# A change to a kernel

A Trainium2 kernel in raw Bass. Each change is traced through the code before it is run; then its result is given, and at the end why.

## The inputs

From the reference program:

~~~python
kernel_name = 'mk_adaln_ffn_d4_seqx_r8_fb1cd3'
~~~

The reference program's inputs, by name, type and shape:

~~~text
x: float32 [4, 256, 256]
fside_BxSxS_0: float32 [4, 256, 256]
cond_512: float32 [4, 64]
L0_cond_w: float32 [256]
L0_cond_u: float32 [256]
L0_ffn_w_gate: float32 [1024, 256]
L0_ffn_w_up: float32 [1024, 256]
L0_ffn_w_down: float32 [256, 1024]
L1_cond_w: float32 [256]
L1_cond_u: float32 [256]
L1_ffn_rw1: float32 [256, 128]
L1_ffn_rw2: float32 [128, 8]
L1_ffn_w1: float32 [8, 256, 1024]
L1_ffn_b1: float32 [8, 1024]
L1_ffn_w2: float32 [8, 1024, 256]
L1_ffn_b2: float32 [8, 256]
L2_cond_w: float32 [256]
L2_cond_u: float32 [256]
L2_ffn_wq_gate: int32 [704, 256]
L2_ffn_s_gate: float32 [704]
L2_ffn_wq_up: int32 [704, 256]
L2_ffn_s_up: float32 [704]
L2_ffn_wq_down: int32 [256, 704]
L2_ffn_s_down: float32 [256]
L3_cond_w: float32 [256]
L3_cond_u: float32 [256]
L3_ffn_ln_w: float32 [256]
L3_ffn_ln_b: float32 [256]
L3_ffn_W1: float32 [1024, 256]
L3_ffn_b1: float32 [1024]
L3_ffn_W2: float32 [256, 1024]
L3_ffn_b2: float32 [256]
~~~

## The kernel

This version passes the check below. Parts that the changes do not touch are left out, as marked.

~~~python
from contextlib import ExitStack
import concourse.bass as bass
from concourse import mybir
P = 128
ALU = mybir.AluOpType
ACT = mybir.ActivationFunctionType
F32 = mybir.dt.float32
BF16 = mybir.dt.bfloat16
I32 = mybir.dt.int32
I16 = mybir.dt.int16
U32 = mybir.dt.uint32
AX = mybir.AxisListType
MAGIC = 1.5 * 2.0 ** 23
def bass_adaln_ffn_stack(nc: bass.Bass, A, out: bass.AP):
    B, S, C = A["x_bsc"].shape[0], 256, 256
    NT = B * S
    T = NT // P
    KC = C // P
    L = 4
    H0 = 1024
    HC0 = H0 // P
    E = A["moe_w1"].shape[0]
    HI = A["moe_w1"].shape[2]
    IC = HI // P
    HC2 = A["q_gateT"].shape[1] // P
# ... lines 26 to 29 left out
    RING = 3
    TILES = (2 * NT + E) // P + E
    with ExitStack() as ctx:
        def sb(name, shape, dt=F32):
            return ctx.enter_context(nc.sbuf_tensor(name, shape, dt))
# ... lines 35 to 38 left out
        ek = sb("ek", [P, KC, NT])
        ekv = sb("ekv", [P, KC, NT])
        g = sb("g", [P, 2, KC, NT])
        y1 = sb("y1", [P, T, C])
        scr = sb("scr", [P, 7360])
        nf, nb, df, db, gv = (scr[:, i * NT:(i + 1) * NT] for i in range(5))
        decay = scr[:, 5 * NT:6 * NT + 1]
        template = scr[:, 6 * NT + 8:7 * NT + 9]
        ratio = sb("ratio", [P, 2, KC, NT])
        yT = sb("yT", [P, KC, NT])
        big = sb("big", [P, 16384])
        small = sb("small", [P, 1200])
        wu = sb("wu", [P, 2, L, KC])
        ew = sb("ew", [P, L, KC])
        cond = sb("cond", [P, B, A["cond"].shape[1]])
        tf = sb("tf", [P, 4, B])
        identf = sb("identf", [P, P])
        identb = sb("identb", [P, P], BF16)
        pick = sb("pick", [P, P], BF16)
        onesf = sb("onesf", [P, P])
        magic = sb("magic", [P, 2])
        w3T = sb("w3T", [P, 2, KC * H3], BF16)
        ps = [ctx.enter_context(nc.psum_tensor(f"bank{i}", [P, 512], F32)) for i in range(8)]
        wgu = big[:, 0:4096].rearrange("p (m k h) -> p m k h", m=2, k=KC)
        wd = big[:, 4096:6144].rearrange("p (c n) -> p c n", c=HC0)
        wgu_t = big[:, 6144:8192].bitcast(BF16).rearrange("p (m k h) -> p m k h", m=2, k=KC)
        wd_t = big[:, 8192:9216].bitcast(BF16).rearrange("p (c n) -> p c n", c=HC0)
        z = big[:, 9216:13312].rearrange("p (t h) -> p t h", t=4)
# ... lines 67 to 73 stand in the diff
        r0 = [big[:, 13312:14336], big[:, 14336:15360], yT[:, 0], yT[:, 0]]
        swept = [(df, db, nf, nb), (yT[:, 0], yT[:, 1], big[:, 11264:12288], big[:, 12288:13312])]
        swept += [swept[0], swept[0]]
        gv0 = [gv, big[:, 15360:16384], gv, gv]
        decay0 = [decay, big[:, 9216:9216 + NT + 1], decay, decay]
        silu0 = big[:, 15360:16384].rearrange("p (b n) -> p b n", b=2)
        W2_AT = KC * HI
        EW = W2_AT + IC * C
        hT = [yT[:, k].rearrange("p (c t) -> p c t", c=IC) for k in range(2)]
        W1_AT = RING * EW + NT
        b1r = big[0:E, W1_AT:W1_AT + HI]
        b1s = big[:, W1_AT + W2_AT:W1_AT + W2_AT + IC * TILES].rearrange("p (c j) -> p c j", c=IC)
        w1c = [w3T[:].rearrange("p m n -> p (m n)").bitcast(F32), big[:, W1_AT:W1_AT + W2_AT], y1[:].rearrange("p t c -> p (t c)")]
        gcT = big[0:2 * E, RING * EW:RING * EW + NT]
        yr = [y1[:], g[:, 0].rearrange("p k (a c) -> p (k a) c", c=C)]
        qgu = scr[:, 0:3072].rearrange("p (m k h) -> p m k h", m=2, k=KC)
        qd = scr[:, 3072:4608].rearrange("p (c n) -> p c n", c=HC2)
        sdrow = scr[:, 4608:4864]
# ... lines 92 to 112 left out
        w3nat = [ek[:].rearrange("p k t -> p (k t)"), ekv[:].rearrange("p k t -> p (k t)")]
        w3q = v[:].rearrange("p k t -> p (k t)").bitcast(BF16).rearrange("p (m n) -> p m n", m=2)
# ... lines 115 to 127 left out
        xg = sb("xg", [P, 3, C])
        ygT = sb("ygT", [P, 2, KC, P])
        nident = ygT[:, 0, 0]
        yo = sb("yo", [P, 2, C])
        squares0 = [xg[:, j // 2].bitcast(BF16)[:, (j % 2) * C:(j % 2 + 1) * C] for j in range(6)] + \
# ... lines 133 to 139 stand in the diff
        cand = small[:, 256:320].rearrange("p (t e) -> p t e", t=T)
        mask = small[:, 320:448].rearrange("p (t k e) -> p t k e", t=T, k=2)
        nmask = small[:, 448:576].rearrange("p (t k e) -> p t k e", t=T, k=2)
        top = small[:, 576:592].rearrange("p (k t) -> p k t", k=2)
        idx = small[:, 592:608].rearrange("p (k t) -> p k t", k=2)
        act_e = small[:, 608:624].rearrange("p (k e) -> p k e", k=2)
        iota_e = small[:, 624:632]
        iota99 = small[:, 632:640]
        rmax = small[:, 640:648]
        rsum = small[:, 648:656]
        gc = small[:, 656:784].rearrange("p (t m e) -> p t m e", t=T, m=2)
        tmp64 = small[:, 784:848].rearrange("p (t e) -> p t e", t=T)
        rt = sb("rt", [P, 6, T * E])
# ... lines 153 to 159 stand in the diff
        tbase = small[:, 88:96]
        iota_t = sb("iota_t", [P, TILES])
        tcmp = sb("tcmp", [P, TILES, E])
        ex3 = small[:, 864:1120].rearrange("p (k n) -> p k n", k=4)
        ex_w = [ex3, tcmp[:].rearrange("p t e -> p (t e)").rearrange("p (k n) -> p k n", k=3)]
        te_ = sb("te_", [P, 3, TILES])
        table = sb("table", [P, 2 * TILES + E], I32)
        crow = sb("crow", [P, E])
        crow_f = sb("crow_f", [P, 1])
        crow_i = sb("crow_i", [P, 1], U32)
        sgu = small[:, 848:860].rearrange("p (m c) -> p m c", m=2)
        st3 = small[:, 1120:1168].rearrange("p (t s) -> p t s", t=T)
# ... lines 172 to 187 stand in the diff
        ld_yr = [sem(f"ld_yr_{i}") for i in range(T)]
        block = ctx.enter_context(nc.Block())
        turns = ["x0"]
        for p in range(G):
            turns += [(p, c) for c in range(HC2)]
# ... lines 193 to 213 left out
        def transpose_w3(pe, te):
            pe.wait_ge(s["w3q"], 2)
            for b in range(4):
                bank = ps[b][:].bitcast(BF16)
                for j in range(8):
                    if b < 2:
                        src = w3q[:, 0, j * C + b * P:j * C + (b + 1) * P]
                    else:
                        c, k = 4 * (b - 2) + j // 2, j % 2
                        src = w3q[:, 1, k * H3:(k + 1) * H3].rearrange("p (i r) -> p r i", r=HC3)[:, c]
# ... lines 224 to 226 left out
        def _(sp):
# ... lines 228 to 230 left out
            sp.dma_start(v[:, 0], kT[:, 0]).then_inc(s["ld_v"], 16)
            sp.dma_start(v[:, 1], kT[:, 1]).then_inc(s["ld_v1"], 16)
            for m, n in enumerate(("gateT", "upT")):
                sp.dma_start(wgu[:, m], A[n].rearrange("(k p) h -> p k h", p=P)).then_inc(s["ld_wgu"], 16)
            sp.dma_start(wd, A["downT"].rearrange("(c p) n -> p c n", p=P)).then_inc(s["ld_wd"], 16)
            sp.dma_start(x[:], A["x_bsc"].rearrange("b (s p) c -> p (b s) c", p=P)).then_inc(s["ld_x"], 16)
            sp.dma_start(rw1[:], A["rw1"].rearrange("(k p) n -> p k n", p=P)).then_inc(s["ld_router"], 16)
            sp.dma_start(rw2[:], A["rw2"]).then_inc(s["ld_router"], 16)
# ... lines 239 to 246 stand in the diff
                if e == RING:
                    sp.wait_ge(s["table_ready"], 1)
                if e >= RING:
                    last = sp.value_load(table[0:1, 2 * TILES + e - RING:2 * TILES + e - RING + 1], min_val=1, max_val=TILES)
                    sp.wait_ge(s["ps2_ready"], last)
                at = (e % RING) * EW
                sp.dma_start(big[:, at:at + W2_AT].rearrange("p (k i) -> p k i", k=KC),
                             A["moe_w1"][e].rearrange("(k p) i -> p k i", p=P)).then_inc(s["ld_w"], 16)
# ... lines 255 to 263 left out
        def _(pool):
            gp = nc.gpsimd
            steps = [0]
            def link(ins):
                steps[0] += 1
                ins.then_inc(s["pool_step"], 1)
                pool.wait_ge(s["pool_step"], steps[0])
# ... lines 271 to 276 left out
            gp.memset(magic[:, 0:1], MAGIC)
            gp.memset(magic[:, 1:2], -MAGIC)
            gp.memset(pexp, -0.5)
            for w in (decay0[0], decay0[1], template):
                gp.memset(w[:, 0:NT + 1:S], 0.0)
# ... lines 282 to 288 stand in the diff
                             pattern=[[1, P]], channel_multiplier=-1)
            gp.memset(reset.rearrange("p (e t) -> p e t", t=T)[:, :, 0:1], 0.0).then_inc(s["iota_done"], 1)
            link(gp.affine_select(out=identf[:], in_=identf[:], compare_op=ALU.not_equal, fill=1.0, base=0,
                                  pattern=[[-1, P]], channel_multiplier=1))
# ... lines 293 to 317 stand in the diff
            pool.wait_ge(s["ld_l3rows"], 16 * 5)
            link(gp.tensor_copy(br, brf))
            link(gp.tensor_tensor(brf[64:P], brf[64:P], br[64:P], ALU.subtract))
            link(gp.tensor_copy(br[64:P], brf[64:P]))
# ... lines 322 to 336 stand in the diff
            for i in range(T):
                for k in range(2):
                    gp.indirect_dma_start(out=yr[k][:, i], out_offset=None, in_=YG,
                                          in_offset=bass.IndirectOffsetOnAxis(ap=posi[:, k, i:i + 1], axis=0))\
                      .then_inc(ld_yr[i], 16)
# ... lines 342 to 344 left out
        def _(act):
            sc = nc.scalar
            steps = [0]
            def link(ins):
                steps[0] += 1
                ins.then_inc(s["act_step"], 1)
                act.wait_ge(s["act_step"], steps[0])
# ... lines 352 to 373 left out
            def ternary(m):
                src = wgu[:, m] if m < 2 else wd
# ... lines 376 to 381 left out
            for b in range(B):
                ins = sc.activation(decay[:, b * S + 1:(b + 1) * S], tf[:, 2, b:b + 1].to_broadcast([P, S - 1]), ACT.Copy,
                                    scale=ew[:, 0, 0:1])
# ... lines 385 to 394 left out
            for m in range(3):
                src = wgu[:, m] if m < 2 else wd
# ... lines 397 to 421 left out
            for i in range(T):
                sc.activation(y0t[:, i], y0t[:, i], ACT.Identity, bias=magic[:, 0:1],
                              scale=kq[:, i:i + 1]).then_inc(s["q_magic"], 1)
            decay_of(3)
            def silu(i):
                for h in range(2):
# ... lines 428 to 431 left out
                    sc.activation(silu0[:, n % 2], ps[6 - 2 * (n % 2)][:], ACT.Silu,
                                  scale=fx[:, 0, i:i + 1]).then_inc(s["silu_ready"], 1)
# ... lines 434 to 438 left out
            def offset(i):
                act.wait_ge(s["scale2"], i // 2 + 1)
                sc.activation(z[:, i % 4], z[:, i % 4], ACT.Identity, bias=magic[:, 0:1],
                              scale=kq[:, i:i + 1]).then_inc(s["q2_magic"], 1)
# ... lines 443 to 474 left out
            for h in range(2):
                for k in range(KC):
                    act.wait_ge(s["y1_tr"], 2 * h + k + 1)
                    sc.activation(yT[:, k, h * 512:(h + 1) * 512], ps[4 + 2 * h + k][:], ACT.Copy).then_inc(s["yT_ready"], 1)
            for h in range(2):
                act.wait_ge(s["rh_ready"], h + 1)
                sc.activation(hrT[:, h * 512:(h + 1) * 512], ps[h][:], ACT.Gelu).then_inc(s["rh_gelu"], 1)
            act.wait_ge(s["lg_shift"], 1)
# ... lines 483 to 502 stand in the diff
                    act.wait_ge(s["ps1_ready"], 2 * (j - 1))
                sc.activation(ygT[:, j % 2].rearrange("p k t -> p (k t)"), ps[0][:, 0:C], ACT.Copy).then_inc(s["xt_copy"], 1)
            def gelu_tile(j):
                if j >= 2:
                    act.wait_ge(s["ps2_ready"], j - 1)
                for c in range(IC):
                    if c % 4 == 0:
                        act.wait_ge(s["ps1_ready"], 2 * j + c // 4 + 1)
                    ins = sc.activation(hT[j % 2][:, c], ps[1 + 2 * (j % 2) + c // 4][:, (c % 4) * P:(c % 4 + 1) * P], ACT.Gelu,
                                        bias=b1s[:, c, j:j + 1])
                    if c % 4 == 3:
                        ins.then_inc(s["h1_ready"], 1)
            def store_yo(j):
                act.wait_ge(s["ps2_ready"], j + 1)
                if j >= 2:
                    act.wait_ge(yg_stored[j % 2], 16 * (j // 2))
# ... lines 519 to 530 stand in the diff
                              A["w3b"].rearrange("(c p) k -> p c k", p=P)).then_inc(s["ld_w3"], 16)
            def load_l2():
                for m, n in enumerate(("q_gateT", "q_upT")):
                    act.dma_start(qgu[:, m].bitcast(I32), A[n].rearrange("(k p) h -> p k h", p=P)).then_inc(s["ld_l2"], 16)
                act.dma_start(qd.bitcast(I32), A["q_downT"].rearrange("(c p) n -> p c n", p=P)).then_inc(s["ld_l2"], 16)
            def load_rows():
                act.wait_ge(s["ratio_ready"], 4)
                for dst, n in ((sdrow, "s_down"), (lnw, "ln_w"), (lnb, "ln_b"), (brf[:, 0:H3], "b3a"), (brf[:, H3:H3 + C], "b3b")):
                    act.dma_start(dst, A[n].unsqueeze(0).to_broadcast([P, A[n].shape[0]])).then_inc(s["ld_l3rows"], 16)
# ... lines 540 to 556 stand in the diff
                sc.activation(w3T[:, 1, (b - 2) * 1024:(b - 1) * 1024], ps[b][:].bitcast(BF16), ACT.Copy).then_inc(s["w3_copy2"], 1)
            for b in range(2, 4):
                act.wait_ge(s["r3_tr"], b + 1)
                sc.activation(r3t[:, 2 * b:2 * b + 2].rearrange("p t c -> p (t c)"), ps[4 + b][:], ACT.Copy).then_inc(s["r3_copy2"], 1)
            def sigmoid_l2(p):
                act.wait_ge(s["xt2_tr"], p + 1)
                sc.activation(yT[:, :, 256 * p:256 * (p + 1)], bank_of(f"x{p}")[:].rearrange("p (k t) -> p k t", k=KC),
                              ACT.Sigmoid).then_inc(s["sig2"], 1)
# ... lines 565 to 569 left out
            def silu_l2(p, c):
# ... lines 571 to 574 left out
                sc.activation(silu2[n % 3], bank_of((p, c))[:, 0:256], ACT.Silu,
                              scale=sgu[:, 0, c:c + 1]).then_inc(s["silu2_ready"], 1)
# ... lines 577 to 633 left out
        def _(dve):
            ve = nc.vector
            steps = [0]
            def link(ins):
                steps[0] += 1
                ins.then_inc(s["dve_step"], 1)
                dve.wait_ge(s["dve_step"], steps[0])
# ... lines 641 to 658 left out
            def sweep(n, of_den, back=None):
# ... lines 660 to 669 left out
                src = (ek if of_den else ekv)[:, k]
                fwd, bwd = swept[n][0:2] if of_den else swept[n][2:4]
                if not back:
                    ve.tensor_tensor_scan(fwd, decay0[n][:, 0:NT], src, 0.0, ALU.mult, ALU.add).then_inc(s["swept"], 1)
# ... lines 674 to 683 left out
                ve.tensor_tensor(gv0[n], g[:, n // KC, n % KC], v[:, n % KC], ALU.mult).then_inc(s["gv0_ready"], 1)
# ... lines 685 to 695 left out
            def y0_of(n):
# ... lines 697 to 701 left out
                ins.then_inc(s["num_used"], 1)
                dve.wait_ge(s["num_used"], n + 1)
                dve.wait_ge(s["sx_ready"], B)
                yk = y0t[:, :, n * P:(n + 1) * P]
                ve.tensor_tensor(yk, yk, d.rearrange("p (t c) -> p t c", t=T), ALU.mult).then_inc(s["y0_ready"], 1)
            def rt1_of(n, b, src):
# ... lines 708 to 772 stand in the diff
            sweep(0, False)
            sweep(1, True)
            make_ekv(1)
            dve.wait_ge(s["wabs_sum"], 1)
            link(ve.tensor_scalar(wmean, ps[7][:, 0:3], 1.0 / (C * H0), 1e-5, ALU.mult, ALU.max))
            ve.reciprocal(wscale, wmean).then_inc(s["wscale_ready"], 1)
# ... lines 779 to 790 left out
            for h in range(2):
                ve.tensor_reduce(amax[:, 4 * h:4 * h + 4], y0t[:, 4 * h:4 * h + 4], AX.X, ALU.max,
                                 apply_absolute_value=True).then_inc(s["stat_max"], 1)
# ... lines 794 to 823 left out
            def amax_z(i):
                dve.wait_ge(s["z_ready"], 2 * i + 2)
                ve.tensor_reduce(amax[:, i:i + 1], z[:, i % 4], AX.X, ALU.max,
                                 apply_absolute_value=True).then_inc(s["amax2"], 1)
            def floor_n3(h):
                dve.wait_ge(s["den_ps"], 4 + h)
                ve.tensor_scalar(dc[1][:, h * 512:(h + 1) * 512], ps[3][:], 1e-8, None, ALU.max).then_inc(s["n3_taken"], 1)
# ... lines 831 to 891 left out
                ve.tensor_tensor(yb, yb, rt1[:, 2 * b:2 * b + 2], ALU.mult).then_inc(s["y1_ready"], 1)
# ... lines 893 to 899 left out
            ve.tensor_tensor(lg, l_ps, rmax.unsqueeze(2).to_broadcast([P, T, E]), ALU.subtract).then_inc(s["lg_shift"], 1)
# ... lines 901 to 914 left out
            ve.tensor_tensor(msum.rearrange("p (e t) -> p t e", t=T), mask[:, :, 0], mask[:, :, 1], ALU.add).then_inc(s["masks_ready"], 1)
# ... lines 916 to 924 left out
            link(ve.tensor_tensor(tbase, tend, nti, ALU.subtract))
            link(ve.tensor_scalar(tbase, tbase, float(P), None, ALU.mult))
            link(ve.scalar_tensor_tensor(slot, offs, 1.0, tbase.unsqueeze(2).to_broadcast([P, E, T]), ALU.add, ALU.add))
            for k in range(2):
# ... lines 929 to 934 stand in the diff
            link(ve.tensor_scalar(te_[:, 0], te_[:, 0], float(E - 1), None, ALU.min))
            link(ve.tensor_scalar(te_[:, 1], te_[:, 0], float(RING), -float(RING), ALU.is_ge, ALU.mult))
            link(ve.tensor_scalar(te_[:, 2], te_[:, 0], 2.0 * RING, -float(RING), ALU.is_ge, ALU.mult))
            link(ve.tensor_tensor(te_[:, 1], te_[:, 1], te_[:, 2], ALU.add))
# ... lines 939 to 946 stand in the diff
            gate, coef = gc[:, :, 1], gc[:, :, 0]
# ... lines 948 to 954 stand in the diff
                link(ve.tensor_tensor(nmask[:, :, k], nmask[:, :, k], top[:, k].unsqueeze(2).to_broadcast([P, T, E]), ALU.mult))
            link(ve.tensor_tensor(coef, nmask[:, :, 0], nmask[:, :, 1], ALU.add))
            ve.tensor_tensor(gate, gate, coef, ALU.add).then_inc(s["gate_ready"], 1)
            def block_scales(n=64, ex3=ex3):
                link(ve.tensor_scalar(ex3[:, 0, 0:n].bitcast(I32), ex3[:, 0, 0:n].bitcast(I32), 0x7F800000, None, ALU.bitwise_and))
# ... lines 960 to 1005 stand in the diff
            for b in range(2):
                dve.wait_ge(s["r3_tr"], b + 1)
                ve.tensor_copy(r3t[:, 2 * b:2 * b + 2].rearrange("p t c -> p (t c)"), ps[4 + b][:]).then_inc(s["r3_copy"], 1)
            dve.wait_ge(s["br_ready"], 1)
            ve.tensor_copy(b1t.rearrange("p (r i) -> p r i", r=HC3),
                           br[:, 0:H3].rearrange("p (i r) -> p r i", r=HC3)).then_inc(s["b1_ready"], 1)
# ... lines 1012 to 1015 left out
                ve.tensor_tensor(pair(x, p), pair(x, p), ps[bias_banks[p]][:], ALU.add).then_inc(s["bias_added"], 1)
# ... lines 1017 to 1020 left out
                    ve.scalar_tensor_tensor(x[:, i], yr[1][:, i], top[:, 1, i:i + 1], x[:, i], ALU.mult, ALU.add).then_inc(s["l1_done"], 1)
# ... lines 1022 to 1024 left out
                ve.tensor_tensor(yT[:, :, c], yT[:, :, c], ratio[:, 0, :, c], ALU.mult).then_inc(s["y2T_ready"], 1)
# ... lines 1026 to 1035 left out
                ve.tensor_tensor(pair(x, p), pair(x, p), ps[3][:], ALU.add).then_inc(s["x_l2"], 1)
# ... lines 1037 to 1040 left out
                ve.tensor_tensor(pair(res, p), y3[p % 2], pair(r3t, p), ALU.mult).then_inc(s["y3_ready"], 1)
# ... lines 1042 to 1048 left out
                ve.tensor_scalar(ss[:, 2 * p:2 * p + 2], mv3[:, 2 * p:2 * p + 2, 1], 1e-5, None, ALU.add).then_inc(s["var3"], 1)
# ... lines 1050 to 1098 left out
                ve.tensor_tensor(x[:, i], x[:, i], ob2, ALU.add).then_inc(s["x_done"], 1)
# ... lines 1100 to 1147 left out
        def _(pe):
            te = nc.tensor
            def add_up(bank, n, part, of_den, tiles):
# ... lines 1151 to 1160 left out
                for i in tiles:
                    at = i - tiles[0]
# ... lines 1163 to 1274 left out
            for h in range(2):
# ... lines 1276 to 1278 left out
                ins.then_inc(s["rh_ready"], 1)
            for i in range(T):
                pe.wait_ge(s["rh_gelu"], i // 4 + 1)
                ins = te.matmul(ps[2][:, i * E:(i + 1) * E], hrT[:, tile_cols(i)], rw2[:], start=True, stop=True)
            ins.then_inc(s["logits"], 1)
# ... lines 1284 to 1297 stand in the diff
                    pe.wait_ge(s["xt_copy"], j)
                for k in range(KC):
                    ins = te.transpose(ps[0][:, k * P:(k + 1) * P], xg[:, j % 3, k * P:(k + 1) * P], identf[:])
                ins.then_inc(s["xt_ready"], 1)
            def down_tile(j, at):
                pe.wait_ge(s["h1_ready"], 2 * j + 2)
                if j >= 2:
                    pe.wait_ge(s["yo_ready"], j - 1)
                for c in range(IC):
                    ins = te.matmul(ps[5 + 2 * (j % 2)][:, 0:C], hT[j % 2][:, c], big[:, bass.ds(at + (W2_AT + c * C), C)],
                                    start=(c == 0), stop=(c == IC - 1))
                ins.then_inc(s["ps2_ready"], 1)
# ... lines 1310 to 1316 stand in the diff
            for j in range(TILES):
                at = pe.value_load(table[0:1, j:j + 1], min_val=0, max_val=(RING - 1) * EW)
                pe.wait_ge(s["w1_ready"], j + 1)
                pe.wait_ge(s["xt_copy"], j + 1)
                if j >= 2:
                    pe.wait_ge(s["h1_ready"], 2 * (j - 1))
                for c in range(IC):
                    for k in range(KC):
                        ins = te.matmul(ps[1 + 2 * (j % 2) + c // 4][:, (c % 4) * P:(c % 4 + 1) * P],
                                        w1c[j % 3][:, k * HI + c * P:k * HI + (c + 1) * P], ygT[:, j % 2, k], start=(k == 0), stop=(k == KC - 1))
                    if c % 4 == 3:
                        ins.then_inc(s["ps1_ready"], 1)
                if j + 1 < TILES:
# ... lines 1330 to 1335 stand in the diff
            pe.wait_ge(s["ratio_ready"], 4)
            pe.wait_ge(s["yo_ready"], TILES)
            ratio_to_tokens(3, 4, s["r3_tr"])
            pe.wait_ge(s["w3_copy"], 2)
            pe.wait_ge(s["w3_copy2"], 2)
            pe.wait_ge(s["r3_copy"], 2)
# ... lines 1342 to 1347 stand in the diff
                    ins.then_inc(s["bias_ready"], 1)
            def x_to_channels(p):
                pe.wait_ge(s["l1_done"], 2 * p + 2)
                if freed(f"x{p}"):
                    of, count = freed(f"x{p}")
# ... lines 1353 to 1448 left out
def kernel(**inputs):
# ... lines 1450 to 1453 left out
    B, S, C = a["x"].shape
# ... lines 1455 to 1488 left out
    A = {n[3:]: nc.dram_tensor(n, w.shape, mybir.dt.from_np(w.dtype), kind="ExternalInput").ap()
# ... lines 1490 to 1494 left out
~~~

## The check

Each version is built for the chip and then run in the instruction-level simulator with its race detector on. The run must end, and the outputs must be finite and agree with the reference within bounds. A version can fail by a data race, a semaphore race, a deadlock, NaN or inf, wrong values, a read of memory that it has not written, or a refusal by the build. The simulator fills memory that was never written with NaN and refuses most reads of bytes that still belong to an earlier tile.

## Change 1, to the kernel above

~~~diff
--- before.py
+++ after.py
@@ -67,7 +67,6 @@
         q0T = big[:, 13312:14336].bitcast(BF16).rearrange("p (k t) -> p k t", k=KC)
         q2T = [big[:, w:w + 512].bitcast(BF16).rearrange("p (c t) -> p c t", c=HC0) for w in (14336, 14848)]
         squares = yT[:, 1, 0:512].bitcast(BF16)
-        den = [df, nf]
         y0t = ratio[:, 0].rearrange("p k t -> p (k t)").rearrange("p (t c) -> p t c", t=T)
         rt1 = ratio[:, 1].rearrange("p k t -> p (k t)").rearrange("p (t c) -> p t c", t=T)
         dc = [w3T[:, k].bitcast(F32) for k in range(2)]
@@ -133,7 +132,7 @@
                    [yo[:, 0].bitcast(BF16)[:, j * C:(j + 1) * C] for j in range(2)]
         zeros = sb("zeros", [P, C])
         tri = sb("tri", [P, P])
-        XG = nc.dram_tensor("slot_rows", (TILES * P, C), F32, kind="Internal").ap()
+        Y1 = nc.dram_tensor("token_rows", (1 + NT, C), F32, kind="Internal").ap()
         YG = nc.dram_tensor("slot_outputs", (TILES * P, C), F32, kind="Internal").ap()
         lg = small[:, 128:192].rearrange("p (t e) -> p t e", t=T)
         pr = small[:, 192:256].rearrange("p (t e) -> p t e", t=T)
@@ -153,7 +152,15 @@
         msum, incl, offs, slot, reset, ctiles = (rt[:, i] for i in range(6))
         posf = small[:, 96:112].rearrange("p (k t) -> p k t", k=2)
         posi = sb("posi", [P, 2, T], U32)
-        iota_p = sb("iota_p", [P, 1])
+        iota_p = sb("iota_p", [P, 2])
+        iota_r = sb("iota_r", [P, P], BF16)
+        iota_i = sb("iota_i", [P, 2, T], BF16)
+        slot_of = sb("slot_of", [P, 3, 2 * T])
+        in_slot = yT[:, 0].bitcast(BF16).rearrange("p (n q) -> p n q", n=2 * T)
+        in_tile = yT[:, 1, 0:T * TILES].bitcast(BF16).rearrange("p (n j) -> p n j", n=2 * T)
+        holds = yT[:, 1, 256:256 + T * 2 * TILES].bitcast(BF16).rearrange("p (n m j) -> p n m j", n=2 * T, m=2)
+        rowf = sb("rowf", [P, 2, TILES])
+        rowi = sb("rowi", [P, TILES], U32)
         of_tile = sb("of_tile", [P, TILES])
         nti = small[:, 72:80]
         tend = small[:, 80:88]
@@ -172,16 +179,15 @@
         mv3 = small[:, 1168:1184].rearrange("p (t s) -> p t s", t=T)
         pexp = small[:, 1184:1192]
         hrT = db
-        NAMES = """zeroed zero_fill ld_sgu ld_v ld_small ld_w ld_w3 ld_cb y1_ready y1_tr cum_ready pos_ready
-            table_ready crow_ready scattered xt_ready xt_copy h1_ready ld_b2
+        NAMES = """zeroed ld_sgu ld_v ld_small ld_w ld_w3 ld_cb y1_ready y1_tr cum_ready pos_ready
+            table_ready crow_ready xt_ready xt_copy h1_ready ld_b2
             yo_ready ld_v1 ld_wgu ld_wd ld_x ld_router ld_l2 ld_l3rows consts iota_done
             act_step dve_step pool_step tf_sum tf_ready tf2_ready decay_ready sx_ready ek_raw ek_ready ekv_ready clamped euk_ready
-            den_ready den_sum num_sum scanned inv_ready gv_ready gv_used ratio_ready gv0_ready swept den_ps num_ps dc_ready n3_taken r0_ready num_used wabs wabs_sum wscale_ready w_ternary y0_ready
+            ratio_ready gv0_ready swept den_ps num_ps dc_ready n3_taken r0_ready num_used wabs wabs_sum wscale_ready w_ternary y0_ready
             stat_sq stat_max stat_tok pow_ready scale_ready q_magic q_tr qT_ready gu_ready
             silu_ready z_ready sq2 amax2 rms2_in rms2_pow scale2 q2_magic q2_tr q2T_ready
-            down_ready x_l0 sig1 yT_ready rh_ready rh_gelu logits lg_shift lg_exp masks_ready             gate_ready gcT_tr gcT_ready ps1_ready ps2_ready bias_ready l1_done w3exp
-            w3q w3t w3_copy l2_int xt2_tr sig2 y2T_ready gu2_ready silu2_ready h2_ready down2 x_l2             r3_tr r3_copy sig3 y3_ready var3 pow3 hq3 hq3_tr hq3T u3_ready a3_ready g3_ready q3_ready
-            q3_tr q3T_ready d3_ready ob_ready x_done stored w3_copy2 r3_copy2 bias_added br_ready b1_ready ld_b1 b1_turned b1s_ready w1_ready""".split()
+            down_ready x_l0 sig1 yT_ready rh_ready rh_gelu logits lg_shift lg_exp masks_ready             gate_ready gcT_tr gcT_ready ps1_ready ps2_ready bias_ready l1_done             w3q w3t w3_copy l2_int xt2_tr sig2 y2T_ready gu2_ready silu2_ready h2_ready down2 x_l2             r3_tr r3_copy sig3 y3_ready var3 pow3 hq3 hq3_tr hq3T u3_ready a3_ready g3_ready q3_ready
+            q3_tr q3T_ready d3_ready ob_ready x_done stored w3_copy2 r3_copy2 bias_added br_ready b1_ready ld_b1 b1_turned b1s_ready w1_ready y1_stored a_ready b_ready rows_ps rows_ready ek_free zero_row""".split()
         s = {n: sem(n) for n in NAMES}
         ld_xg = [sem(f"ld_xg_{i}") for i in range(3)]
         yg_stored = [sem(f"yg_stored_{i}") for i in range(2)]
@@ -239,8 +245,7 @@
             sp.dma_start(cb[E:2 * E, :], A["moe_b2"]).then_inc(s["ld_b2"], 16)
             sp.dma_start(sgu, A["s_gu"]).then_inc(s["ld_sgu"], 16)
             sp.wait_ge(s["zeroed"], 1)
-            sp.dma_start(XG.rearrange("(n p) c -> p n c", p=P),
-                         zeros[:].unsqueeze(1).to_broadcast([P, TILES, C])).then_inc(s["zero_fill"], 16)
+            sp.dma_start(Y1[0:1, :], zeros[0:1, :]).then_inc(s["zero_row"], 16)
             sp.wait_ge(s["x_l0"], T)
             sp.dma_start(b1r, A["moe_b1"]).then_inc(s["ld_b1"], 16)
             for e in range(E):
@@ -282,7 +287,13 @@
             link(gp.iota(cand[:, 0, :].bitcast(I32), pattern=[[1, E]], base=0, channel_multiplier=0))
             gp.tensor_copy(iota_e, cand[:, 0, :].bitcast(I32))
             link(gp.iota(crow_i[:].bitcast(I32), pattern=[[0, 1]], base=0, channel_multiplier=1))
-            gp.tensor_copy(iota_p[:], crow_i[:].bitcast(I32))
+            gp.tensor_copy(iota_p[:, 0:1], crow_i[:].bitcast(I32))
+            link(gp.iota(rowi[:, 0:1].bitcast(I32), pattern=[[0, 1]], base=1, channel_multiplier=1))
+            gp.tensor_copy(iota_p[:, 1:2], rowi[:, 0:1].bitcast(I32))
+            link(gp.iota(xg[:, 0, 0:P].bitcast(I32), pattern=[[1, P]], base=0, channel_multiplier=0))
+            gp.tensor_copy(iota_r[:], xg[:, 0, 0:P].bitcast(I32))
+            link(gp.iota(xg[:, 1, 0:2 * T].bitcast(I32), pattern=[[0, 2], [1, T]], base=0, channel_multiplier=0))
+            gp.tensor_copy(iota_i[:], xg[:, 1, 0:2 * T].bitcast(I32).rearrange("p (k t) -> p k t", k=2))
             link(gp.iota(table[:, 0:TILES], pattern=[[1, TILES]], base=0, channel_multiplier=0))
             gp.tensor_copy(iota_t[:], table[:, 0:TILES])
             gp.affine_select(out=tri[:], in_=tri[:], compare_op=ALU.is_gt, fill=0.0, base=0,
@@ -293,25 +304,24 @@
             gp.affine_select(out=nident, in_=nident, compare_op=ALU.not_equal, fill=-1.0, base=0,
                              pattern=[[-1, P]], channel_multiplier=1)
             gp.tensor_copy(identb[:], identf[:]).then_inc(s["consts"], 1)
-            def make_g(n):
-                l, k = (n // KC) % 2, n % KC
-                pool.wait_ge(s["euk_ready"], n + 1)
-                link(gp.tensor_tensor(g[:, l, k], g[:, l, k], ek[:, k], ALU.subtract))
-                gp.tensor_tensor(gv, g[:, l, k], v[:, k], ALU.mult).then_inc(s["gv_ready"], 1)
             def power(i, src_sem, n, dst, src, dst_sem):
                 pool.wait_ge(src_sem, n)
                 gp.tensor_tensor(dst, src, pexp[:, 0:dst.shape[1]], ALU.pow).then_inc(dst_sem, 1)
             power(0, s["stat_tok"], 1, r_, ss, s["pow_ready"])
             for q in range(T // 2):
                 power(q, s["rms2_in"], q + 1, r_[:, 2 * q:2 * q + 2], ss[:, 2 * q:2 * q + 2], s["rms2_pow"])
-            make_g(4)
-            pool.wait_ge(s["pos_ready"], 1)
-            pool.wait_ge(s["y1_ready"], T // 2)
-            pool.wait_ge(s["zero_fill"], 16)
-            for i in range(T):
-                for k in range(2):
-                    gp.indirect_dma_start(out=XG, out_offset=bass.IndirectOffsetOnAxis(ap=posi[:, k, i:i + 1], axis=0),
-                                          in_=y1[:, i], in_offset=None).then_inc(s["scattered"], 16)
+            for b in range(T // 2):
+                pool.wait_ge(s["y1_ready"], b + 1)
+                gp.dma_start(Y1[1 + 2 * b * P:1 + (2 * b + 2) * P, :].rearrange("(t p) c -> p t c", p=P),
+                             y1[:, 2 * b:2 * b + 2]).then_inc(s["y1_stored"], 16)
+            pool.wait_ge(s["y1_stored"], 16 * (T // 2))
+            pool.wait_ge(s["zero_row"], 16)
+            pool.wait_ge(s["rows_ready"], 1)
+            for j in range(TILES):
+                if j >= 3:
+                    pool.wait_ge(s["xt_ready"], j - 2)
+                gp.indirect_dma_start(out=xg[:, j % 3], out_offset=None, in_=Y1,
+                                      in_offset=bass.IndirectOffsetOnAxis(ap=rowi[:, j:j + 1], axis=0)).then_inc(ld_xg[j % 3], 16)
             link(gp.memset(pick[:], 0.0))
             for row in (0, 64, 96):
                 link(gp.memset(pick[row:row + 1, :], 1.0))
@@ -322,15 +332,10 @@
             link(gp.tensor_tensor(brf[96:P], brf[96:P], br[96:P], ALU.subtract))
             gp.tensor_copy(br[96:P], brf[96:P]).then_inc(s["br_ready"], 1)
             pool.wait_ge(s["br_ready"], 1)
-            for m in range(2):
-                pool.wait_ge(s["w3exp"], m + 1)
-                w3v = w3nat[m].rearrange("p (n j) -> p n j", j=32)
-                half = ex_w[m][:, 1].unsqueeze(2).to_broadcast([P, 64, 32])
-                link(gp.tensor_tensor(w3v, w3v, half, ALU.add))
-                gp.tensor_tensor(w3q[:, m].rearrange("p (n j) -> p n j", j=32), w3v, half, ALU.subtract).then_inc(s["w3q"], 1)
             for b in range(2):
                 pool.wait_ge(yg_stored[b], 16 * (TILES // 2))
             pool.wait_ge(s["crow_ready"], 1)
+            pool.wait_ge(s["pos_ready"], 1)
             pool.wait_ge(s["ratio_ready"], 4)
             gp.indirect_dma_start(out=cb[0:E, :], out_offset=None, in_=YG,
                                   in_offset=bass.IndirectOffsetOnAxis(ap=crow_i[0:E, :], axis=0)).then_inc(s["ld_cb"], 16)
@@ -483,20 +488,24 @@
             sc.activation(pr, lg, ACT.Exp).then_inc(s["lg_exp"], 1)
             for n in range(4, 2 * L):
                 euk(n)
-            for h in range(2):
+            def copy_gcT(h):
                 act.wait_ge(s["gcT_tr"], h + 1)
-                sc.activation(gcT[:, h * 512:(h + 1) * 512], ps[4 + h][0:2 * E, :], ACT.Copy).then_inc(s["gcT_ready"], 1)
-            act.wait_ge(s["den_ready"], 1)
-            link(sc.activation(ratio[:, 1, 0], den[0], ACT.Ln))
-            sc.activation(ratio[:, 1, 0], ratio[:, 1, 0], ACT.Exp, scale=-1.0).then_inc(s["inv_ready"], 1)
+                sc.activation(gcT[:, h * 512:(h + 1) * 512], ps[6][0:2 * E, :], ACT.Copy).then_inc(s["gcT_ready"], 1)
+            def copy_w1(j):
+                at = act.value_load(table[0:1, j:j + 1], min_val=0, max_val=(RING - 1) * EW)
+                landed = act.value_load(table[0:1, TILES + j:TILES + j + 1], min_val=32, max_val=32 * E)
+                act.wait_ge(s["ld_w"], landed)
+                if j >= 3:
+                    act.wait_ge(s["ps1_ready"], 2 * (j - 3) + 2)
+                elif j == 2:
+                    act.wait_ge(s["y1_stored"], 16 * (T // 2))
+                sc.activation(w1c[j % 3], big[:, bass.ds(at, W2_AT)], ACT.Copy).then_inc(s["w1_ready"], 1)
+            act.wait_ge(s["table_ready"], 1)
+            copy_w1(0)
             act.wait_ge(s["b1_turned"], 1)
-            sc.activation(b1s, ps[6][:, 0:IC * TILES].rearrange("p (c j) -> p c j", c=IC), ACT.Copy).then_inc(s["b1s_ready"], 1)
+            sc.activation(b1s, ps[5][:, 0:IC * TILES].rearrange("p (c j) -> p c j", c=IC), ACT.Copy).then_inc(s["b1s_ready"], 1)
+            copy_w1(1)
             sc.preload_act_table(ACT.Gelu)
-            act.wait_ge(s["scattered"], 16 * 2 * T)
-            def load_xg(j):
-                if j >= 3:
-                    act.wait_ge(s["xt_ready"], j - 2)
-                act.dma_start(xg[:, j % 3], XG[j * P:(j + 1) * P, :]).then_inc(ld_xg[j % 3], 16)
             def copy_xT(j):
                 act.wait_ge(s["xt_ready"], j + 1)
                 if j >= 2:
@@ -519,12 +528,10 @@
                 sc.activation(yo[:, j % 2], ps[5 + 2 * (j % 2)][:, 0:C], ACT.Copy).then_inc(s["yo_ready"], 1)
                 act.wait_ge(s["yo_ready"], j + 1)
                 act.dma_start(YG[j * P:(j + 1) * P, :], yo[:, j % 2]).then_inc(yg_stored[j % 2], 16)
-            for j in range(3):
-                load_xg(j)
             act.wait_ge(s["b1s_ready"], 1)
             copy_xT(0)
             def load_w3():
-                act.wait_ge(s["swept"], 17)
+                act.wait_ge(s["ek_free"], 1)
                 act.dma_start(w3nat[0].rearrange("p (c k) -> p c k", c=HC3),
                               A["w3a"].rearrange("(p c) k -> p c k", c=HC3)).then_inc(s["ld_w3"], 16)
                 act.dma_start(w3nat[1].rearrange("p (c k) -> p c k", c=KC),
@@ -540,17 +547,19 @@
             for j in range(TILES):
                 if j == 15:
                     load_w3()
+                elif j == 17:
+                    load_rows()
                 elif j == 18:
-                    load_rows()
-                elif j == 19:
                     load_l2()
                 gelu_tile(j)
                 if j + 1 < TILES:
                     copy_xT(j + 1)
-                if j + 3 < TILES:
-                    load_xg(j + 3)
+                if j + 2 < TILES:
+                    copy_w1(j + 2)
                 if j >= 1:
                     store_yo(j - 1)
+                if j in (1, 2):
+                    copy_gcT(j - 1)
             store_yo(TILES - 1)
             for b in range(2, 4):
                 act.wait_ge(s["w3t"], b + 1)
@@ -708,65 +717,32 @@
                 c = slice((n % KC) * P, (n % KC + 1) * P)
                 return ve.scalar_tensor_tensor(rt1[:, 2 * b:2 * b + 2, c], dc[n % 2][:, b * 256:(b + 1) * 256].rearrange("p (t c) -> p t c", t=2),
                                                tf[:, 0, b:b + 1], src.rearrange("p (t c) -> p t c", t=2), ALU.mult, ALU.mult)
-            def scans(n, of_den):
+            def late_ratio(n):
                 l, k = n // KC, n % KC
-                if of_den:
-                    link(ve.tensor_scalar(decay[:], template[:], ew[:, l, k:k + 1], None, ALU.mult))
-                src, fwd, bwd = (ek, den[n % 2], db) if of_den else (ekv, ratio[:, l % 2, k], nb)
-                ve.tensor_tensor_scan(fwd, decay[:, 0:NT], src[:, k], 0.0, ALU.mult, ALU.add)
-                ins = ve.tensor_tensor_scan(bwd[:, ::-1], decay[:, NT:0:-1], src[:, k, ::-1], 0.0, ALU.mult, ALU.add)
-                link(ins)
-            def sums(n):
-                l, k = n // KC, n % KC
-                num = ratio[:, l % 2, k]
-                ve.tensor_tensor(den[n % 2], den[n % 2], db[:], ALU.add)
+                num, gk = ratio[:, l % 2, k], g[:, l % 2, k]
+                link(ve.tensor_scalar(decay[:], template[:], ew[:, l, k:k + 1], None, ALU.mult))
+                ve.tensor_tensor_scan(df, decay[:, 0:NT], ek[:, k], 0.0, ALU.mult, ALU.add)
+                ve.tensor_tensor_scan(db[:, ::-1], decay[:, NT:0:-1], ek[:, k, ::-1], 0.0, ALU.mult, ALU.add)
+                ve.tensor_tensor_scan(num, decay[:, 0:NT], ekv[:, k], 0.0, ALU.mult, ALU.add)
+                ve.tensor_tensor_scan(nb[:, ::-1], decay[:, NT:0:-1], ekv[:, k, ::-1], 0.0, ALU.mult, ALU.add)
+                dve.wait_ge(s["euk_ready"], n + 1)
+                link(ve.tensor_tensor(gk, gk, ek[:, k], ALU.subtract))
+                ins = ve.tensor_tensor(gv, gk, v[:, k], ALU.mult)
+                if n == 2 * L - 1:
+                    ins.then_inc(s["ek_free"], 1)
+                link(ve.tensor_tensor(df, df, db[:], ALU.add))
                 link(ve.tensor_tensor(num, num, nb[:], ALU.add))
-                dve.wait_ge(s["gv_ready"], n - 3)
-                link(ve.tensor_tensor(den[n % 2], den[n % 2], g[:, l % 2, k], ALU.add))
-                ve.tensor_scalar(den[n % 2], den[n % 2], 1e-8, None, ALU.max).then_inc(s["den_ready"], 1)
-                ve.tensor_tensor(num, num, gv, ALU.add).then_inc(s["gv_used"], 1)
-            def finish_ratio(n, factor):
-                l, k = n // KC, n % KC
-                num = ratio[:, l % 2, k]
-                if n == 4:
-                    dve.wait_ge(s["gv_used"], 1)
+                link(ve.tensor_tensor(df, df, gk, ALU.add))
+                if n == 2 * L - 1:
+                    dve.wait_ge(s["ek_free"], 1)
+                link(ve.tensor_tensor(num, num, gv, ALU.add))
+                link(ve.tensor_scalar(df, df, 1e-8, None, ALU.max))
+                link(ve.reciprocal(df, df))
                 for b in range(B):
                     c = slice(b * S, (b + 1) * S)
-                    ins = ve.scalar_tensor_tensor(num[:, c], den[n % 2][:, c], factor[:, b:b + 1], num[:, c],
-                                                  ALU.mult, ALU.mult)
+                    ins = ve.scalar_tensor_tensor(num[:, c], df[:, c], tf[:, 3, b:b + 1], num[:, c], ALU.mult, ALU.mult)
                 ins.then_inc(s["ratio_ready"], 1)
                 dve.wait_ge(s["ratio_ready"], n - 3)
-            def newton_ratio(n):
-                dve.wait_ge(s["inv_ready"], 1)
-                d, r = den[n % 2], ratio[:, 1, 0]
-                link(ve.tensor_tensor(d, d, r, ALU.mult))
-                link(ve.scalar_tensor_tensor(d, d, 2.0, r, ALU.subtract, ALU.mult))
-                finish_ratio(n, tf[:, 0])
-            def ratio_step(n, step):
-                l, k = n // KC, n % KC
-                num, gk, d = ratio[:, l % 2, k], g[:, l % 2, k], den[n % 2]
-                if step < 2:
-                    scans(n, step == 0)
-                elif step == 2:
-                    dve.wait_ge(s["euk_ready"], n + 1)
-                    link(ve.tensor_tensor(gk, gk, ek[:, k], ALU.subtract))
-                    ve.tensor_tensor(gv, gk, v[:, k], ALU.mult)
-                    ins = ve.tensor_tensor(d, d, db[:], ALU.add)
-                    if n == 2 * L - 1:
-                        ins.then_inc(s["swept"], 1)
-                        dve.wait_ge(s["swept"], 17)
-                    else:
-                        link(ins)
-                elif step == 3:
-                    link(ve.tensor_tensor(d, d, gk, ALU.add))
-                    link(ve.tensor_scalar(d, d, 1e-8, None, ALU.max))
-                    link(ve.reciprocal(d[:, 0:512], d[:, 0:512]))
-                elif step == 4:
-                    link(ve.tensor_tensor(num, num, nb[:], ALU.add))
-                    link(ve.reciprocal(d[:, 512:1024], d[:, 512:1024]))
-                elif step == 5:
-                    link(ve.tensor_tensor(num, num, gv, ALU.add))
-                    finish_ratio(n, tf[:, 3])
             sweep(0, True)
             make_ekv(0)
             make_gv(0)
@@ -929,6 +905,18 @@
                 link(ve.tensor_tensor(tmp64, mask[:, :, k], slot.rearrange("p (e t) -> p t e", t=T), ALU.mult))
                 link(ve.tensor_reduce(posf[:, k], tmp64, AX.X, ALU.add))
             ve.tensor_copy(posi[:], posf).then_inc(s["pos_ready"], 1)
+            flat = posf.rearrange("p k t -> p (k t)")
+            link(ve.tensor_scalar(slot_of[:, 0], flat, 1.0 / P, -0.5 + 1.0 / 256, ALU.mult, ALU.add))
+            link(ve.tensor_scalar(slot_of[:, 0], slot_of[:, 0], MAGIC, MAGIC, ALU.add, ALU.subtract))
+            ve.scalar_tensor_tensor(slot_of[:, 1], slot_of[:, 0], -float(P), flat, ALU.mult, ALU.add)
+            link(ve.tensor_tensor(in_tile, iota_t[:].unsqueeze(1).to_broadcast([P, 2 * T, TILES]),
+                                  slot_of[:, 0].unsqueeze(2).to_broadcast([P, 2 * T, TILES]), ALU.is_equal))
+            ve.tensor_tensor(holds[:, :, 0], in_tile, iota_i[:].rearrange("p k t -> p (k t)").unsqueeze(2).to_broadcast([P, 2 * T, TILES]), ALU.mult)
+            ve.tensor_scalar(holds[:, :, 1], in_tile, iota_p[:, 1:2], None, ALU.mult).then_inc(s["b_ready"], 1)
+            for k in range(2):
+                c = slice(k * T, (k + 1) * T)
+                ve.tensor_tensor(in_slot[:, c], iota_r[:].unsqueeze(1).to_broadcast([P, T, P]),
+                                 slot_of[:, 1, c].unsqueeze(2).to_broadcast([P, T, P]), ALU.is_equal).then_inc(s["a_ready"], 1)
             link(ve.tensor_tensor(tcmp[:], iota_t[:].unsqueeze(2).to_broadcast([P, TILES, E]),
                                   tend.unsqueeze(1).to_broadcast([P, TILES, E]), ALU.is_ge))
             link(ve.tensor_reduce(te_[:, 0], tcmp[:], AX.X, ALU.add))
@@ -939,8 +927,12 @@
             link(ve.tensor_tensor(te_[:, 1], te_[:, 1], te_[:, 0], ALU.add))
             ve.tensor_scalar(table[:, 0:TILES], te_[:, 1], float(EW), None, ALU.mult)
             ve.tensor_scalar(table[:, TILES:2 * TILES], te_[:, 0], 32.0, 32.0, ALU.mult, ALU.add)
-            ve.tensor_scalar(of_tile[:], te_[:, 0], iota_p[:], None, ALU.is_equal)
+            ve.tensor_scalar(of_tile[:], te_[:, 0], iota_p[:, 0:1], None, ALU.is_equal)
             ve.tensor_copy(table[:, 2 * TILES:], tend).then_inc(s["table_ready"], 1)
+            dve.wait_ge(s["rows_ps"], 1)
+            link(ve.tensor_copy(rowf[:, 0], ps[6][:, TILES:2 * TILES]))
+            link(ve.scalar_tensor_tensor(rowf[:, 1], ps[6][:, 0:TILES], float(P), rowf[:, 0], ALU.mult, ALU.add))
+            ve.tensor_copy(rowi[:], rowf[:, 1]).then_inc(s["rows_ready"], 1)
             link(ve.tensor_tensor(crow[:], tbase, identf[:, 0:E], ALU.mult))
             link(ve.tensor_reduce(crow_f[:], crow[:], AX.X, ALU.add))
             ve.tensor_copy(crow_i[:], crow_f[:]).then_inc(s["crow_ready"], 1)
@@ -948,7 +940,7 @@
             ve.tensor_tensor(gate, mask[:, :, 0], top[:, 0].unsqueeze(2).to_broadcast([P, T, E]), ALU.mult)
             link(ve.tensor_tensor(tmp64, mask[:, :, 1], top[:, 1].unsqueeze(2).to_broadcast([P, T, E]), ALU.mult))
             link(ve.tensor_tensor(gate, gate, tmp64, ALU.add))
-            link(ve.tensor_reduce(act_e, ps[3][:, 128:128 + 2 * T * E].rearrange("p (t k e) -> p k e t", t=T, k=2), AX.X, ALU.add))
+            link(ve.tensor_reduce(act_e, ps[7][:, 0:2 * T * E].rearrange("p (t k e) -> p k e t", t=T, k=2), AX.X, ALU.add))
             link(ve.tensor_scalar(act_e, act_e, 1.0, None, ALU.min))
             for k in range(2):
                 link(ve.tensor_tensor(nmask[:, :, k], nmask[:, :, k], act_e[:, k].unsqueeze(1).to_broadcast([P, T, E]), ALU.mult))
@@ -960,46 +952,22 @@
                 link(ve.tensor_scalar(ex3[:, 0, 0:n], ex3[:, 0, 0:n], 2.0 ** -120, None, ALU.max))
                 ve.tensor_scalar(ex3[:, 1, 0:n], ex3[:, 0, 0:n], MAGIC / 64.0, None, ALU.mult)
                 return ve.tensor_scalar(ex3[:, 2, 0:n], ex3[:, 0, 0:n], 127.0 / 64.0, None, ALU.mult)
-            def copy_w1(j):
-                at = dve.value_load(table[0:1, j:j + 1], min_val=0, max_val=(RING - 1) * EW)
-                landed = dve.value_load(table[0:1, TILES + j:TILES + j + 1], min_val=32, max_val=32 * E)
-                dve.wait_ge(s["ld_w"], landed)
-                if j >= 3:
-                    dve.wait_ge(s["ps1_ready"], 2 * (j - 3) + 2)
-                elif j == 1:
-                    dve.wait_ge(s["b1_turned"], 1)
-                elif j == 2:
-                    dve.wait_ge(s["scattered"], 16 * 2 * T)
-                ve.tensor_copy(w1c[j % 3], big[:, bass.ds(at, W2_AT)]).then_inc(s["w1_ready"], 1)
-            dve.wait_ge(s["table_ready"], 1)
-            copy_w1(0)
-            copy_w1(1)
-            scans(4, True)
-            scans(4, False)
-            sums(4)
-            newton_ratio(4)
-            for j in range(TILES):
-                if j + 2 < TILES:
-                    copy_w1(j + 2)
-                if j < 18:
-                    ratio_step(5 + j // 6, j % 6)
-                elif 19 <= j < 23:
-                    m = (j - 19) // 2
-                    w3v = w3nat[m].rearrange("p (n j) -> p n j", j=32)
-                    if j == 19:
-                        dve.wait_ge(s["ld_w3"], 32)
-                    if j % 2:
-                        link(ve.tensor_reduce(ex_w[m][:, 0], w3v, AX.X, ALU.max, apply_absolute_value=True))
-                        link(block_scales(64, ex_w[m]))
-                    else:
-                        ve.tensor_tensor(w3v, w3v, ex_w[m][:, 2].unsqueeze(2).to_broadcast([P, 64, 32]),
-                                         ALU.min).then_inc(s["w3exp"], 1)
-                elif j == 23:
-                    dve.wait_ge(s["ld_l2"], 48)
-                    ve.tensor_scalar(qgu, qgu.bitcast(I32), 128.0, None, ALU.subtract)
-                    dve.wait_ge(s["ld_l3rows"], 16 * 5)
-                    ve.scalar_tensor_tensor(qd, qd.bitcast(I32), 128.0, sdrow.unsqueeze(1).to_broadcast([P, HC2, C]),
-                                            ALU.subtract, ALU.mult).then_inc(s["l2_int"], 1)
+            for n in range(4, 2 * L):
+                late_ratio(n)
+            dve.wait_ge(s["ld_w3"], 32)
+            for m in range(2):
+                w3v = w3nat[m].rearrange("p (n j) -> p n j", j=32)
+                half = ex_w[m][:, 1].unsqueeze(2).to_broadcast([P, 64, 32])
+                link(ve.tensor_reduce(ex_w[m][:, 0], w3v, AX.X, ALU.max, apply_absolute_value=True))
+                link(block_scales(64, ex_w[m]))
+                link(ve.tensor_tensor(w3v, w3v, ex_w[m][:, 2].unsqueeze(2).to_broadcast([P, 64, 32]), ALU.min))
+                link(ve.tensor_tensor(w3v, w3v, half, ALU.add))
+                ve.tensor_tensor(w3q[:, m].rearrange("p (n j) -> p n j", j=32), w3v, half, ALU.subtract).then_inc(s["w3q"], 1)
+            dve.wait_ge(s["ld_l2"], 48)
+            ve.tensor_scalar(qgu, qgu.bitcast(I32), 128.0, None, ALU.subtract)
+            dve.wait_ge(s["ld_l3rows"], 16 * 5)
+            ve.scalar_tensor_tensor(qd, qd.bitcast(I32), 128.0, sdrow.unsqueeze(1).to_broadcast([P, HC2, C]),
+                                    ALU.subtract, ALU.mult).then_inc(s["l2_int"], 1)
             for b in range(2):
                 dve.wait_ge(s["w3t"], b + 1)
                 ve.tensor_copy(w3T[:, 0, b * 1024:(b + 1) * 1024], ps[b][:].bitcast(BF16)).then_inc(s["w3_copy"], 1)
@@ -1284,14 +1252,22 @@
             pe.wait_ge(s["masks_ready"], 1)
             te.matmul(ps[3][:, 0:T * E], tri[:], msum, start=True, stop=True)
             te.matmul(ps[3][:, T * E:2 * T * E], onesf[:], msum, start=True, stop=True)
-            te.matmul(ps[3][:, 128:128 + 2 * T * E], onesf[:], small[:, 320:448], start=True, stop=True).then_inc(s["cum_ready"], 1)
-            pe.wait_ge(s["gate_ready"], 1)
-            for i in range(T):
-                ins = te.transpose(ps[4 + i // 4][0:2 * E, (i % 4) * P:(i % 4 + 1) * P],
-                                   gc[:, i].rearrange("p m e -> p (m e)"), identf[:])
-                if i % 4 == 3:
-                    ins.then_inc(s["gcT_tr"], 1)
-            pe.wait_ge(s["gcT_ready"], 2)
+            te.matmul(ps[7][:, 0:2 * T * E], onesf[:], small[:, 320:448], start=True, stop=True).then_inc(s["cum_ready"], 1)
+            pe.wait_ge(s["b_ready"], 1)
+            for n in range(2 * T):
+                pe.wait_ge(s["a_ready"], n // T + 1)
+                ins = te.matmul(ps[6][:, 0:2 * TILES], in_slot[:, n], holds[:, n].rearrange("p m j -> p (m j)"),
+                                start=(n == 0), stop=(n == 2 * T - 1))
+            ins.then_inc(s["rows_ps"], 1)
+            def turn_gates(h):
+                pe.wait_ge(s["gate_ready"], 1)
+                if h:
+                    pe.wait_ge(s["gcT_ready"], 1)
+                else:
+                    pe.wait_ge(s["rows_ready"], 1)
+                for i in range(4):
+                    ins = te.transpose(ps[6][0:2 * E, i * P:(i + 1) * P], gc[:, 4 * h + i].rearrange("p m e -> p (m e)"), identf[:])
+                ins.then_inc(s["gcT_tr"], 1)
             def x_transpose(j):
                 pe.wait_ge(ld_xg[j % 3], 16 * (j // 3 + 1))
                 if j >= 1:
@@ -1310,7 +1286,7 @@
             pe.wait_ge(s["table_ready"], 1)
             pe.wait_ge(s["ld_b1"], 16)
             for c in range(IC):
-                ins = te.matmul(ps[6][:, c * TILES:(c + 1) * TILES], b1r[:, c * P:(c + 1) * P], of_tile[0:E, :], start=True, stop=True)
+                ins = te.matmul(ps[5][:, c * TILES:(c + 1) * TILES], b1r[:, c * P:(c + 1) * P], of_tile[0:E, :], start=True, stop=True)
             ins.then_inc(s["b1_turned"], 1)
             x_transpose(0)
             before = None
@@ -1330,6 +1306,8 @@
                     x_transpose(j + 1)
                 if j >= 1:
                     down_tile(j - 1, before)
+                if j in (1, 2):
+                    turn_gates(j - 1)
                 before = at
             down_tile(TILES - 1, before)
             transpose_w3(pe, te)
@@ -1342,6 +1320,7 @@
             pe.wait_ge(s["r3_copy2"], 2)
             pe.wait_ge(s["ld_b2"], 16)
             pe.wait_ge(s["ld_cb"], 16)
+            pe.wait_ge(s["gcT_ready"], 2)
             for i in range(T):
                 ins = te.matmul(ps[bias_banks[i // 2]][:, (i % 2) * C:(i % 2 + 1) * C], gcT[:, tile_cols(i)], cb[:], start=True, stop=True)
                 if i % 2:
~~~

### Trace

1. Hunks in order.
- `den` removed. DRAM `XG` becomes `Y1` (1+NT rows).
- New `iota_p[:,1]`, `iota_r`, `iota_i`, `slot_of`, `rowf`, `rowi`; `in_slot`, `in_tile` and `holds` alias yT.
- Ten semaphores go, seven come.
- SP writes Y1 row 0 instead of zero-filling.
- Pool: new iotas through xg and rowi; `make_g` and the scatter go; it stores y1 and gathers xg; its w3 arithmetic goes.
- Act: `copy_gcT` through bank 6, `copy_w1`, b1s from bank 5, no `load_xg`; load turns 17 and 18.
- DVE: `late_ratio`, slot matrices, row numbers, act_e from bank 7, w3 in one run.
- PE: 16 row matmuls in bank 6, `turn_gates`, b1 in bank 5.

2. Shapes. With B=4 and E=8: NT=1024, T=8, TILES=2056//128+8=24. `in_slot` is 1024 words, 2048 bf16, 16×128. `in_tile` is words 0:192, 384 bf16, 16×24. `holds` is words 256:640, 768 bf16, 16×2×24. No overlap and all within 1024 words.

3. Are the row numbers right? Slot s=128t+q becomes t+q/128-0.496. For q=0 this is t-0.496 and for q=127 t+0.496, both rounding to t. `slot_of[:,1]` is then q. `holds` carries i (at most 7) and p+1 (at most 128), exact in bf16, as are 0..127 in `iota_r`. The matmul gives [q, 48]; `rowf[:,1]` = 128·i + p + 1. Y1 row 1+128i+p holds token (i,p), by `"(t p) c -> p t c"`. An empty slot sums to 0, the zero row. The maximum is 1024 in a 1025-row tensor, so nothing goes out of bounds.

4. Is the accumulation group intact? One group in bank 6, `start=(n == 0)`, always the same 48 columns and 128 partitions. The combine op takes one PSUM input (`ps[6][:, 0:TILES]`), with `rowf[:,0]` in SBUF and linked, which respects the single-PSUM-input limit of the Trainium skill's PSUM page.

5. Who holds yT before `in_slot`? The rh matmuls read yT; PE issues the cum matmuls later, MATMULs complete in program order, and posf derives from the cum result. The following writer is `hT[0]`/`hT[1]` by gelu, behind `ps1_ready`, which PE raises after the row matmuls. `in_tile` is last read by DVE before `b_ready`. Each `in_slot` half is covered by `a_ready` 1 and 2 (n//8+1).

6. Bank 6. The y1 transposes left it through Act copies with `yT_ready`, required by rh for h=1 in lines partly left out. DVE reads rows after `rows_ps`; `turn_gates(0)` waits `rows_ready`; Act copies after `gcT_tr` 1; `turn_gates(1)` waits `gcT_ready` 1. Tiles use banks 0, 1–4, 5 and 7 only, so bank 6 is private.

7. Bank 7: act_e is read by DVE while `down_tile(1)` writes it. Does anything order them? PE iteration 1 runs `down_tile(0)` (bank 5), then `turn_gates(0)` with `pe.wait_ge(s["gate_ready"], 1)`; gate_ready follows the act_e reduce. `down_tile(1)` is in iteration 2, so it is ordered. Bank 5: `down_tile(0)` needs `h1_ready` 2, which Act raises after copying b1s out.

8. w1 copies. `w1c[0]` is w3T, whose dc views DVE read earlier than `table_ready`. `w1c[1]` is big[13312:15360], covering b1r; Act runs it after `b1_turned`. `w1c[2]` is y1, behind `y1_stored` 64: four DMAs, all of whose increments are needed for 64. For j=3, `ps1_ready` 2; for j=23, 42: the matmuls of tile 20 are done. PE waits `w1_ready` j+1.

9. Could `copy_w1(j+2)` wait on work later in Act's own queue? The load of expert e waits `ps2_ready` ≥ tend(e-3). If experts could be empty, tend(e-3) could be j+2 and need `gelu_tile(j+1)`: deadlock. The slots use `offs, 1.0, tbase`, the crow gather reads row tbase per expert, TILES counts 2·NT+E, and the table load has `min_val=1`: every expert appears to own a reserved row and hence at least one tile. The nti line itself is left out. Then tile j+2 first of e gives tend(e-3) ≤ j, and `down_tile(j-1)` suffices. PE reaches it in iteration j after `xt_copy` j+1, needing `h1_ready` 2j and `yo_ready` j-2, from `store_yo(j-3)` in Act iteration j-2. Act has done `gelu_tile(j)` and `copy_xT(j+1)` already. Trip j=1: if tile 3 is the first of expert 3, tend(0)=1, and `down_tile(0)` is enough. Trip 0: tile 2 uses experts 0–2, resident. No cycle.

10. Gate copies: Act in trip 1 waits `gcT_tr` 1 after `store_yo(0)`; PE raises it after `down_tile(0)`. Trip 2 is alike with `down_tile(1)`. gate_ready on DVE depends only on `rows_ps`, raised before tile 0. gcT's words 12288:13312 lie between the ring and W1_AT, and PE's bias matmuls wait `gcT_ready` 2.

11. Pool: gather j≥3 waits `xt_ready` j-2, so tile j-3 has left its buffer; the same wait shows its `ld_xg` count was consumed before gather j adds 16. Gathers wait `y1_stored` 64, `zero_row` 16 and `rows_ready`, so DRAM and offsets are complete. The last gather needs `xt_ready` 21. Nothing the tiles need follows on Pool. The removed `pos_ready` wait returns ahead of the yr gathers, and the yr overwrites of y1 and g stay behind `yg_stored` and `ratio_ready` 4.

12. Constants: Pool reads xg for `iota_r`/`iota_i` before raising `consts`; `squares0` later overwrites xg from layer 0. The printed lines do not show that chain whole, but y0 comes from PE work, whose identity operands are among these constants. rowi is rewritten by DVE far later.

13. `late_ratio`: decay linked; four scans read it; link on gk completes them before `df+db`; the num sum is linked; n=7 raises `ek_free` on gv, after every ek and ekv read in DVE order, and waits it before using gv. `reciprocal` then the product with tf[:,3] is the old n≥5 form, while n=4 formerly used tf[:,0] after a Newton step that gave a negative reciprocal. So tf[:,3] for n=4 is a sign-consistent replacement. hrT=db was read by the logits matmuls long before.

14. Late loads: `load_w3` waits `ek_free`. `load_rows` at 17 waits `ratio_ready` 4, and `load_l2` at 18 follows on the Act queue, so scr is free. DVE waits `ld_w3` 32, `ld_l2` 48 and `ld_l3rows` 80, none needing DVE again. w3q increments twice, as PE expects.

15. Space: additions are 4+256+32+192+192+96 = 772 bytes per partition. Several allocations are left out, so a total cannot be formed.

16. Weighing: the riskiest new access is act_e in bank 7 against `down_tile(1)`, closed by the gate_ready wait in `turn_gates(0)`; next is the ring wait now on Act, closed by one tile per expert. Remaining doubt lies in hidden lines, the two-dimensional iota pattern and space. The forecast is a pass.

Verdict before the run: it passes the check (chance of passing: 82 in 100).

### Result

The version failed with a data race.

~~~text
RaceCondition: Serialization hazard (Pool instruction with Q7 core 4 reading SBUF partitions 64-79 then Pool instruction with Q7 core 0 reading SBUF partitions 64-79): the earlier instruction completes at semaphore $237 >= 128 and engine Pool has only waited for $237 >= 112 when the current instruction issues; two Q7 cores both reading, or both writing, the same 16 SBUF partitions at the same time can corrupt data and hang the Pool engine (seen on trn2 hardware). Make the Pool engine wait for the earlier instruction's completion before it issues the current one.
Earlier instruction:
I-307 :  PL DMACopy out=[dt.float32@xg_set:[[768, 128], [1, 256]]] in=[dt.float32@token_rows_set:[[256, 1025], [1, 256]], dt.uint32@rowi_set+21:[[24, 128], [1, 1]], R[Pool_last_index_305]] queue=qPoolDynamic mode=Copy oob_is_err=True cce_op=AluOpType.bypass single_packet=False ant_dge_precooked=False  update:S[ld_xg_0]+=16
Current instruction:
I-327 :  PL TensorTensor wait:S[pool_step]>=12 out=[dt.float32@scr_set+476160:[[7360, 64], [1, 1280]]] in=[dt.float32@scr_set+476160:[[7360, 64], [1, 1280]], dt.bfloat16@scr_set+955392:[[14720, 64], [1, 1280]]] op=AluOpType.subtract  update:S[pool_step]++1
~~~

## Trying a fix

The message pairs a Pool gather reading `rowi` column 21 with the subtract on `brf[64:P]`. With `TILES` 24, gathers 0, 3, ..., 21 raise `ld_xg_0` eight times, so j=21 completes at 128. The last loop wait, `xt_ready` 21, proves only tiles 0 to 20, and tile 18 is the seventh on that semaphore: 112. Core 4 may still be reading partitions 64-79 while the subtract, starting at partition 64, gives them to core 0. Formerly Act waited `scattered` before `load_rows`, so `ld_l3rows` covered the scatters; the new gather loop has no such closing wait. Gathers 22 and 23 are equally open, as is the subtract on `brf[96:P]`. Waits on all three semaphores straight after the loop cover every later Pool instruction.

~~~diff
--- before.py
+++ after.py
@@ -323,4 +323,6 @@
                 gp.indirect_dma_start(out=xg[:, j % 3], out_offset=None, in_=Y1,
                                       in_offset=bass.IndirectOffsetOnAxis(ap=rowi[:, j:j + 1], axis=0)).then_inc(ld_xg[j % 3], 16)
+            for b in range(3):
+                pool.wait_ge(ld_xg[b], 16 * (TILES // 3))
             link(gp.memset(pick[:], 0.0))
             for row in (0, 64, 96):
~~~

Each of the three `ld_xg` semaphores receives eight increments of 16, so 128 is its final count, and no later increment can disturb the wait. The last gathers need only `xt_ready` up to 21 and no later Pool work, so the waits add no cycle. They allocate nothing. The following memsets and both subtracts then start after every `rowi` read. What remains is a second fault hidden by this one, likely in left-out lines; a pass is expected. Chance of passing: 87 in 100.

The patched version passed the check.

The run confirms that waiting for all 24 gathers clears the reported hazard and that the check reports no second fault behind it; the patched version was not run on a chip. The waits cure the fault: Pool waits for the gathers' own completion. They give up the overlap of the last gathers with the `pick` memsets. The same three waits also cover the subtraction on `brf[96:P]`, which no run tested alone.

## Why change 1 failed

The deciding rule comes from the message: Pool must have waited for the earlier instruction's completion, itself or through another engine, before it issues an instruction in which a different core also reads, or also writes, the same 16 SBUF partitions. Here the cores of the subtract are counted from partition 64, and both instructions read partitions 64-79. A wait that frees a buffer for its next gather gives no such order for the last gather in that buffer.

Before the change, `act.wait_ge(s["scattered"], 16 * 2 * T)` stood ahead of `load_rows` on Act, and Pool's `ld_l3rows` wait passed that order on.

The overlap hazard is real on trn2. Whether this instance strikes is not run: the linked full `pick` memset lies between, and the Trainium skill's GPSIMD page has each core start an instruction after finishing its share of the previous one.

The trace in hindsight. Step 11 went wrong. It recorded "The last gather needs `xt_ready` 21" and then "Nothing the tiles need follows on Pool", checking data and deadlock but not the Pool compute that follows the gathers. It assumed that buffer reuse waits were all the gathers needed, but the last three have no successor in their buffers. Step 16 went wrong with it: it put the remaining doubt in hidden lines, the iota pattern and space, and forecast a pass.

The printed `brf[64:P]` operand shows the shifted core map, and `elif j == 17:` with `load_rows()` shows that Pool's data wait does not depend on gather 21 having landed. Listing the waits lost with `scattered` would have exposed the vanished path through Act; step 1 named the removal of the scatter and counted its semaphore, but no step followed the order that Act's wait on it had supplied. Step 11's `xt_ready` and `y1_stored` counts are themselves correct, as are the semaphore totals in step 1 and the 772 bytes in step 15.

To carry over. When Pool instructions, indirect DMAs included, are moved or replaced, look for pairs in which two different cores both read, or both write, the same 16 partitions, as an operand with another start partition can bring about. Check that Pool has waited for the earlier one's completion, for indirect DMAs the last one per semaphore, and trace any removed wait that supplied this order through another engine.
